# Division of the first ring of row-tile loads between the SP and Activation DMA queues

A Trainium2 kernel in raw Bass, reviewed for correctness before it was run.

## The reference

~~~python
import numpy as np
import jax
import jax.numpy as jnp
def _softmax(x, axis=-1):
    return jax.nn.softmax(x, axis=axis)
def _gelu(x):
    return jax.nn.gelu(x, approximate=True)
def _silu(x):
    return jax.nn.silu(x)
def _sigmoid(x):
    return jax.nn.sigmoid(x)
def _layernorm(x, axis=-1, eps=1e-05):
    m = jnp.mean(x, axis=axis, keepdims=True)
    v = jnp.var(x, axis=axis, keepdims=True)
    return (x - m) / jnp.sqrt(v + eps)
def _scatter_add(tgt, idx, src, axis=0):
    return tgt.at[idx].add(src)
def _segment_sum(src, seg, n):
    return jax.ops.segment_sum(src, seg, n)
kernel_name = 'mk_flamingo_gated_d1_seqx_r8_892359'
def setup_inputs(seed: int=0):
    np.random.seed(seed)
    _w = jnp.asarray
    def _rec_inputs():
        import jax
        import jax.numpy as jnp
        _rk = jax.random.key(seed)
        x = 0.5 + 0.2887 * jax.random.normal(jax.random.fold_in(_rk, 1), (4, 256, 256), jnp.float32)
        _lenS = 256 - jax.random.randint(jax.random.fold_in(_rk, 7), (4,), 0, max(1, 256 // 4) + 1, jnp.int32)
        _lenS2 = 256 - jax.random.randint(jax.random.fold_in(_rk, 8), (4,), 0, max(1, 256 // 4) + 1, jnp.int32)
        _ctx_512P = jax.random.normal(jax.random.fold_in(_rk, 11), (4, 16, 64), jnp.float32)
        _ctx_512c = jax.random.dirichlet(jax.random.fold_in(_rk, 511), 0.3 * jnp.ones((16,), jnp.float32), (4, 256))
        _ctx_512t = jnp.einsum('bsk,bkd->bsd', _ctx_512c, _ctx_512P)
        _ctx_512t = _ctx_512t * jax.lax.rsqrt(jnp.mean(jnp.square(_ctx_512t)) + 1e-12) * 0.953939
        ctx_512 = 7.22013e-05 + 1.00017 * (_ctx_512t + 0.3 * jax.random.normal(jax.random.fold_in(_rk, 611), (4, 256, 64), jnp.float32))
        _g = jax.random.normal(jax.random.fold_in(_rk, 9001), (2, 1), jnp.float32)
        _g = jnp.sign(_g) * jnp.maximum(jnp.abs(_g), 1.0) + (_g == 0) * 1.0
        g_xattn = _g[0]
        g_ffn = _g[1]
        return (x, ctx_512, g_xattn, g_ffn)
    x, ctx_512, g_xattn, g_ffn = _rec_inputs()
    def _L0_xattn_setup():
        import jax, jax.numpy as jnp
        import numpy as np
        P_ASEM = 0.6
        key = jax.random.key(seed)
        k1, k2, k3 = jax.random.split(key, 3)
        B, N, D = (8, 256, 64)
        x = jax.random.normal(k1, (B, N, D), dtype=jnp.float32)
        adj = jax.random.uniform(k2, (B, N, N), dtype=jnp.float32)
        bound = 1.0 / np.sqrt(2 * D)
        W = jax.random.uniform(k3, (1, 2 * D), dtype=jnp.float32, minval=-bound, maxval=bound)
        b = jnp.zeros((1,), dtype=jnp.float32)
        return {'x': x, 'adj': adj, 'W': W, 'b': b}
    _L0_xattn_all = _L0_xattn_setup()
    _L0_xattn_in = {k: v for k, v in _L0_xattn_all.items() if k in ('W', 'b')}
    del _L0_xattn_all
    def _L0_ffn_setup():
        import jax, jax.numpy as jnp
        import numpy as np
        H = 256
        M = 176
        E = 32
        TOPK = 6
        G = 8
        TOPK_G = 4
        SH = 2
        B, S = (1, 128)
        key = jax.random.key(seed)
        ks = jax.random.split(key, 9)
        sc = 0.02
        return {'x': jax.random.normal(ks[0], (B, S, H), dtype=jnp.float32), 'w_router': jax.random.normal(ks[1], (H, E), dtype=jnp.float32) * sc, 'corr_bias': jax.random.normal(ks[2], (E,), dtype=jnp.float32) * 0.1, 'gate_w': jax.random.normal(ks[3], (E, H, M), dtype=jnp.float32) * sc, 'up_w': jax.random.normal(ks[4], (E, H, M), dtype=jnp.float32) * sc, 'down_w': jax.random.normal(ks[5], (E, M, H), dtype=jnp.float32) * sc, 'sh_gate_w': jax.random.normal(ks[6], (H, M * SH), dtype=jnp.float32) * sc, 'sh_up_w': jax.random.normal(ks[7], (H, M * SH), dtype=jnp.float32) * sc, 'sh_down_w': jax.random.normal(ks[8], (M * SH, H), dtype=jnp.float32) * sc}
    _L0_ffn_all = _L0_ffn_setup()
    _L0_ffn_in = {k: v for k, v in _L0_ffn_all.items() if k in ('w_router', 'corr_bias', 'gate_w', 'up_w', 'down_w', 'sh_gate_w', 'sh_up_w', 'sh_down_w')}
    del _L0_ffn_all
    return {'x': x, 'ctx_512': ctx_512, 'g_xattn': g_xattn, 'g_ffn': g_ffn, 'L0_xattn_W': _L0_xattn_in['W'], 'L0_xattn_b': _L0_xattn_in['b'], 'L0_ffn_w_router': _L0_ffn_in['w_router'], 'L0_ffn_corr_bias': _L0_ffn_in['corr_bias'], 'L0_ffn_gate_w': _L0_ffn_in['gate_w'], 'L0_ffn_up_w': _L0_ffn_in['up_w'], 'L0_ffn_down_w': _L0_ffn_in['down_w'], 'L0_ffn_sh_gate_w': _L0_ffn_in['sh_gate_w'], 'L0_ffn_sh_up_w': _L0_ffn_in['sh_up_w'], 'L0_ffn_sh_down_w': _L0_ffn_in['sh_down_w']}
def reference(x, ctx_512, g_xattn, g_ffn, L0_xattn_W, L0_xattn_b, L0_ffn_w_router, L0_ffn_corr_bias, L0_ffn_gate_w, L0_ffn_up_w, L0_ffn_down_w, L0_ffn_sh_gate_w, L0_ffn_sh_up_w, L0_ffn_sh_down_w):
    import jax
    import jax.numpy as jnp
    def _L0_xattn_ref(x, adj, W, b):
        import jax, jax.numpy as jnp
        import numpy as np
        P_ASEM = 0.6
        D = x.shape[-1]
        Wi = W[:, :D]
        Wj = W[:, D:]
        si = jnp.einsum('bnd,d->bn', x, Wi[0])
        sj = jnp.einsum('bnd,d->bn', x, Wj[0])
        xij = jax.nn.sigmoid(si[:, :, None] + sj[:, None, :] + b[0])
        return P_ASEM * xij + (1.0 - P_ASEM) * adj
    def _L0_ffn_ref(x, w_router, corr_bias, gate_w, up_w, down_w, sh_gate_w, sh_up_w, sh_down_w):
        import jax, jax.numpy as jnp
        import numpy as np
        H = 256
        M = 176
        E = 32
        TOPK = 6
        G = 8
        TOPK_G = 4
        SH = 2
        B, S = (1, 128)
        b, s, h = x.shape
        xf = x.reshape(-1, h)
        T = xf.shape[0]
        logits = xf @ w_router
        scores = jax.nn.sigmoid(logits)
        sfc = scores + corr_bias
        grp = sfc.reshape(T, G, E // G)
        top2, _ = jax.lax.top_k(grp, 2)
        group_scores = top2.sum(-1)
        _, gidx = jax.lax.top_k(group_scores, TOPK_G)
        group_mask = jax.nn.one_hot(gidx, G, dtype=jnp.float32).sum(axis=1) > 0
        score_mask = jnp.repeat(group_mask, E // G, axis=1)
        masked = jnp.where(score_mask, sfc, -jnp.inf)
        _, topk_idx = jax.lax.top_k(masked, TOPK)
        topk_w = jnp.take_along_axis(scores, topk_idx, axis=1)
        combine = jnp.zeros((T, E), dtype=x.dtype).at[jnp.arange(T)[:, None], topk_idx].add(topk_w)
        g = jnp.einsum('th,ehm->etm', xf, gate_w)
        u = jnp.einsum('th,ehm->etm', xf, up_w)
        eo = jnp.einsum('etm,emh->eth', jax.nn.silu(g) * u, down_w)
        routed = jnp.einsum('te,eth->th', combine, eo)
        shared = jax.nn.silu(xf @ sh_gate_w) * (xf @ sh_up_w) @ sh_down_w
        return (routed + shared).reshape(b, s, h)
    x = x + jnp.tanh(g_xattn[0]) * _L0_xattn_ref(ctx_512, _layernorm(x, axis=-1), L0_xattn_W, L0_xattn_b)
    x = x + jnp.tanh(g_ffn[0]) * _L0_ffn_ref(_layernorm(x, axis=-1), L0_ffn_w_router, L0_ffn_corr_bias, L0_ffn_gate_w, L0_ffn_up_w, L0_ffn_down_w, L0_ffn_sh_gate_w, L0_ffn_sh_up_w, L0_ffn_sh_down_w)
    return x
_drawn_inputs = setup_inputs
def setup_inputs(seed=0):
    import zlib
    import numpy as np
    out = dict(_drawn_inputs(seed))
    spreads = {}
    factors = {'L0_ffn_w_router': 4.16,
     'L0_ffn_corr_bias': 3.511,
     'L0_ffn_gate_w': 2.938,
     'L0_ffn_up_w': 2.907,
     'L0_ffn_down_w': 2.915,
     'L0_ffn_sh_gate_w': 2.894,
     'L0_ffn_sh_up_w': 2.829,
     'L0_ffn_sh_down_w': 2.845}
    for name, (base, spread) in spreads.items():
        noise = np.random.default_rng([zlib.crc32(name.encode()), seed]).standard_normal(out[name].shape)
        drawn = base * np.exp(spread * noise) if base else spread * noise
        out[name] = jnp.asarray(drawn.astype(out[name].dtype))
    for name, factor in factors.items():
        out[name] = (out[name] * factor).astype(out[name].dtype)
    return out
~~~

## The kernel before

This version passed the check below.

Parts that the change does not touch are left out, as marked.

~~~python
import math
from contextlib import ExitStack
import concourse.bass as bass
from concourse import mybir
F32 = mybir.dt.float32
BF16 = mybir.dt.bfloat16
I32 = mybir.dt.int32
ALU = mybir.AluOpType
ACT = mybir.ActivationFunctionType
X = mybir.AxisListType.X
P = 128
P_ASEM = 0.6
EPS = 1e-5
TOPK = 6
GROUPS = 8
TOPK_GROUPS = 4
ROUND = 16
XRING = 8
YRING = ROUND
SUMS = 3
ABSENT = -3.0e38
CHOSEN = 3.0e38
BARRED = -1.0e30
def gated_xattn_moe(nc, x, ctx, g_xattn, g_ffn, w_adj, b_adj, w_router, corr_bias, gate_w, up_w, down_w,
                    sh_gate_w, sh_up_w, sh_down_w, out):
    B, N, H = x.shape
    D = ctx.shape[2]
    E, _, M = gate_w.shape
    T = B * N
    J = T // P
    HALVES = N // P
    K = H // P
    I = 2
    MI = M // I
    MS = sh_gate_w.shape[1]
    CHUNKS = [slice(c, min(c + P, MS)) for c in range(0, MS, P)]
    C = len(CHUNKS)
    PER = E // GROUPS
    PAIRS = T * TOPK
    TILES = (PAIRS - E) // P + E
    ROUNDS = -(-TILES // ROUND)
    LEAST = -(-PAIRS // (P * ROUND)) - 1
    ROW = H + E + 1
    PAIR = 2 * T + P
    HOME = PAIR // 4
    GROUP = J // B
    JH = J // 2
    REST = 16 * (J - JH) * TOPK
    BATCH = E // 8
    FETCH = {t: t - XRING + (t > XRING) for t in range(XRING, 2 * ROUND)}
    SEGS = 3
    SOON = E - BATCH
    FLOW = 3
    GUARDS = 8
    AHEAD = 6
    INTO = [s % SUMS for s in range(ROUND - 4)] + [0, 1, 0, 1]
    LEFT = sorted(range(SUMS), key=lambda i: max(s for s in range(ROUND) if INTO[s] == i))
    PLACED = [range(0, GROUP), range(GROUP, JH), range(JH, J)]
    with ExitStack() as stack:
        def sb(name, shape, dt=F32):
            return stack.enter_context(nc.sbuf_tensor(name, shape, dt))
        def bank(name):
            return stack.enter_context(nc.psum_tensor(name, [P, 512], F32))
        def sem(name):
            return stack.enter_context(nc.semaphore(name))
        rows_dram = nc.dram_tensor("rows_dram", [E // 2 * PAIR + P, ROW], F32, kind="Internal").ap()
        sums_dram = [nc.dram_tensor(f"sum{i}_dram", [T + P, H], F32, kind="Internal").ap() for i in range(SUMS)]
# ... lines 68 to 77 left out
        ctxT = xnT[0:D, 0, :]
        xg_own = sb("xg", [P, XRING - JH, ROW])
        xg = [xg_own[:, i, :] for i in range(XRING - JH)] + [rows[:, j, :] for j in range(JH)]
        ident = sb("ident", [P, P])
        before = sb("before", [P, P], BF16)
# ... lines 83 to 105 left out
        xc = sb("xc", [P, J])
        sib = sb("sib", [P, J])
        scores = sb("scores", [P, J, E])
        gkey = sb("gkey", [P, J, GROUPS + 8 - TOPK_GROUPS])
        gmark = sb("gmark", [P, J, GROUPS + 8 - TOPK_GROUPS])
        best = sb("best", [P, J, 8])
        key = sb("key", [P, J, E + 8 - TOPK])
        mark = sb("mark", [P, J, E + 8 - TOPK])
        chosen = sb("chosen", [P, J, E])
        chosen_b = sb("chosen_b", [P, J, E], BF16)
        row_i = sb("row_i", [P, J, 8], I32)
        counted = sb("counted", [P, 2, E])
        cnt_i = sb("cnt_i", [P, 3, E], I32)
        upto_i = sb("upto_i", [P, 3, E], I32)
        upto = sb("upto", [P, 1 + SEGS, E])
        seg = sb("seg", [P, SEGS, E])
        tend = sb("tend", [P, SEGS, E])
        tbase = sb("tbase", [P, SEGS, E])
        zero = sb("zero", [P, 1])
        past = sb("past", [P, SEGS, E])
        cur = sb("cur", [P, SEGS, E])
        picked = sb("picked", [P, 4, SEGS * E])
        found = sb("found", [P, 4])
        need = sb("need", [P, SEGS])
        limit = sb("limit", [P, 1])
        begin = sb("begin", [P, 1])
        full_at = sb("full_at", [P, 1])
        home = sb("home", [P, 1])
        tile_of = sb("tile_of", [P, 2])
        tiles = sb("tiles", [2, P], I32)
        low = sb("low", [P, P])
        lean = low
        high = sb("high", [P, P])
        round_at = sb("round_at", [1, ROUNDS - 2])
        round_is = sb("round_is", [1, ROUNDS - 2])
        last_f = sb("last_f", [1, 1])
        last_i = sb("last_i", [1, 1], I32)
        idx = sb("idx", [P, YRING], I32)
        wt = sb("wt", [P, YRING])
        sgate_flat = sgate[:, :, :].rearrange("p k m -> p (k m)")
        sg = sgate_flat[:, 0:2 * M].rearrange("p (a m) -> p a m", a=2)
        h = sgate_flat[:, 2 * M:4 * M].rearrange("p (a m) -> p a m", a=2)
        hT = sup[:, :, :].rearrange("p k m -> p (k m)")[:, 0:4 * P].rearrange("p (a k t) -> p a k t", a=2, k=2)
        xT = sdown[:, :, :].rearrange("p i c -> p (i c)")[:, 0:4 * P].rearrange("p (s k t) -> p s k t", s=2, k=K)
        y = ([xnT[:, k, s * H:(s + 1) * H] for k in range(K) for s in range(T // H)]
             + [w[:, :, :].rearrange("p j e -> p (j e)")[:, 0:H] for w in (scores, chosen, key, mark)]
             + [rows[:, j, 0:H] for j in range(JH, J)])
        ON_ROWS = YRING - (J - JH)
        late = wgu[:, E - BATCH:E, :, :, :].rearrange("p e g k m -> p (e g k m)")
        sh = late[:, 0:2 * C * GROUP * P].rearrange("p (a c t) -> p a c t", a=2, c=C)
        work = late[:, 2 * C * GROUP * P:2 * C * GROUP * P + 4 * H].rearrange("p (a c) -> p a c", a=4)
        ctx_sb = work[:, 0:2, :].rearrange("p a (b d) -> p (a b) d", d=D)
        sig = work
        sfc = comb
        pair = chosen[:, :, :].rearrange("p j e -> p (j e)").rearrange("p (a b) -> p a b", a=4)
        sums = [wgu[:, i * 4:i * 4 + 3, :, :, :].rearrange("p e g k m -> p (e g k m)")[:, 0:J * H].rearrange("p (j c) -> p j c", c=H)
                for i in range(SUMS)]
        pX = [bank(f"pX{i}") for i in range(2)]
        pG = [bank(f"pG{i}") for i in range(2)]
        pH = [bank(f"pH{i}") for i in range(2)]
        pY = [bank(f"pY{i}") for i in range(2)]
        sj_banks = [pG[0], pG[1], pY[0], pY[1]]
        si_banks, warm_bank = pX, pH[1]
        pos_banks = [pH[0][:, 2 * P:4 * P], pH[0], pH[1]]
        count_bank = pH[1][:, 4 * E:6 * E]
        tiles_bank, limit_bank = pH[0][0:2, 0:P], pH[0][:, P:2 * P]
        s_xin = [sem(f"s_xin{b}") for b in range(B)]
        s_ctx, s_wadj, s_gates, s_cb, s_wr, s_shw = (sem(n) for n in
            ("s_ctx", "s_wadj", "s_gates", "s_cb", "s_wr", "s_shw"))
        s_expw = [sem(f"s_expw{i}_{part}") for i in range(8) for part in range(3)]
        s_ready = sem("s_ready")
        s_const, s_clear = sem("s_const"), sem("s_clear")
        s_guard = [sem(f"s_guard{i}") for i in range(GUARDS)]
        s_dve, s_pool, s_table = sem("s_dve"), sem("s_pool"), sem("s_table")
        s_tanh, s_ctxT, s_ctxTc, s_wide, s_sj, s_sib = (sem(n) for n in
            ("s_tanh", "s_ctxT", "s_ctxTc", "s_wide", "s_sj", "s_sib"))
        s_var, s_rstd, s_sig, s_x1 = sem("s_var"), sem("s_rstd"), sem("s_sig"), sem("s_x1")
        s_xn, s_xnT, s_xnTc, s_logit, s_score = (sem(n) for n in ("s_xn", "s_xnT", "s_xnTc", "s_logit", "s_score"))
        s_chosen, s_pos, s_slot, s_tile_of, s_tableT, s_tiles = (sem(n) for n in
            ("s_chosen", "s_pos", "s_slot", "s_tile_of", "s_tableT", "s_tiles"))
        s_scat, s_rest, s_placed = sem("s_scat"), sem("s_rest"), sem("s_placed")
        s_shg, s_shs, s_shh, s_shy, s_shyc = (sem(n) for n in ("s_shg", "s_shs", "s_shh", "s_shy", "s_shyc"))
        s_gu, s_silu, s_h, s_hT, s_hTc, s_y, s_yc = (sem(n) for n in
            ("s_gu", "s_silu", "s_h", "s_hT", "s_hTc", "s_y", "s_yc"))
        s_xT, s_xTc, s_taken = sem("s_xT"), sem("s_xTc"), sem("s_taken")
        s_go, s_passed = sem("s_go"), sem("s_passed")
        s_load = [sem(f"s_load{i}") for i in range(XRING)]
        s_add = [sem(f"s_add{i}") for i in range(YRING)]
        s_sums = [[sem(f"s_sum{i}_{b}") for b in range(B)] for i in range(SUMS)]
        s_fin, s_out = sem("s_fin"), sem("s_out")
        x_rows = x.rearrange("b (h p) c -> p (b h) c", p=P)
        out_rows = out.rearrange("b (h p) c -> p (b h) c", p=P)
        block = stack.enter_context(nc.Block())
        def load_last(eng):
            return eng.value_load(last_i[0:1, 0:1], min_val=LEAST - 1, max_val=ROUNDS - 2) + 1
        def load(eng, t, s, all_placed=False):
            v = eng.value_load(tiles[1:2, bass.ds(t, 1)], min_val=0, max_val=4 * (E // 2 * PAIR - P) + SEGS - 1)
            at = v >> 2
            known = isinstance(t, int)
            if not all_placed:
                eng.wait_ge(s_placed, (v & 3) + 1)
                eng.sem_inc(s_passed, 1)
            if not known or t >= XRING:
                eng.wait_ge(s_xT, t - (XRING - 1))
                if not known:
                    eng.sem_inc(s_passed, 1)
                eng.wait_ge(s_taken, t - (XRING - 1))
                if not known:
                    eng.sem_inc(s_passed, 1)
            eng.dma_start(xg[s % XRING], rows_dram[bass.ds(at, P), :]).then_inc(s_load[s % XRING], 16)
        @block.sync
        def _(sp):
            def weights_there(n):
                sp.wait_ge(s_expw[n], 16)
                if n % 3 == 2:
                    sp.sem_inc(s_ready, BATCH)
            sp.dma_start(ctx_sb, ctx.rearrange("b (h p) d -> p (b h) d", p=P)).then_inc(s_ctx, 16)
            for b in range(B):
                sp.dma_start(xs[:, b * HALVES:(b + 1) * HALVES, :],
                             x_rows[:, b * HALVES:(b + 1) * HALVES, :]).then_inc(s_xin[b], 16)
            sp.dma_start(cb[:, :], corr_bias.partition_broadcast(P)).then_inc(s_cb, 16)
            sp.dma_start(wr[:, :, :], w_router.rearrange("(p k) e -> p k e", k=K)).then_inc(s_wr, 16)
            sp.dma_start(sgate[:, :, :], sh_gate_w.rearrange("(p k) m -> p k m", k=K)).then_inc(s_shw, 16)
            sp.dma_start(sup[:, :, :], sh_up_w.rearrange("(p k) m -> p k m", k=K)).then_inc(s_shw, 16)
            for i, c in enumerate(CHUNKS):
                sp.dma_start(sdown[0:c.stop - c.start, i, :], sh_down_w[c, :]).then_inc(s_shw, 16)
            def weights(i, part):
                n = 3 * i + part
                if n >= FLOW:
                    weights_there(n - FLOW)
                es = slice(i * BATCH, (i + 1) * BATCH)
                if part == 0:
                    sp.dma_start(wd[:, es, :, :].rearrange("p e i c -> p e (i c)"),
                                 down_w[es].rearrange("e (p i) c -> p e (i c)", i=I)).then_inc(s_expw[n], 16)
                else:
                    if i == 7 and part == 1:
                        sp.wait_ge(s_x1, J)
                        sp.wait_ge(s_shy, J)
                    sp.dma_start(wgu[:, es, part - 1, :, :].rearrange("p e k m -> p e (k m)"),
                                 (gate_w, up_w)[part - 1][es].rearrange("e (p k) m -> p e (k m)", k=K)).then_inc(s_expw[n], 16)
            for i in range(AHEAD):
                for part in range(3):
                    weights(i, part)
            sp.wait_ge(s_tiles, 1)
            sp.wait_ge(s_scat, 16 * JH * TOPK)
            for t in range(XRING // 2, XRING):
                load(sp, t, t)
            for i in range(AHEAD, 8):
                for part in range(3):
                    weights(i, part)
            def guard(i):
                es = slice(i * E // 2 // GUARDS, (i + 1) * E // 2 // GUARDS)
                if i >= 2:
                    sp.wait_ge(s_guard[i - 2], 16)
                sp.dma_start(rows_dram[0:E // 2 * PAIR, :].rearrange("(e q) c -> q e c", q=PAIR)[T:T + P, es, :],
                             zeros[:, :].unsqueeze(1).to_broadcast([P, E // 2 // GUARDS, ROW])).then_inc(s_guard[i], 16)
            sp.wait_ge(s_const, 3)
            for n in range(24 - FLOW, 24):
                weights_there(n)
            for i in range(GUARDS):
                guard(i)
            for i in range(GUARDS - 2, GUARDS):
                sp.wait_ge(s_guard[i], 16)
            sp.wait_ge(s_placed, 2)
            sp.sem_inc(s_placed, 1)
            last = load_last(sp)
            with sp.Fori(2, ROUNDS) as i:
                with sp.If(i < last + 1):
                    for s in range(ROUND):
                        load(sp, i * ROUND + s, s, all_placed=True)
            sp.wait_ge(s_gu, last * ROUND + ROUND)
            sp.sem_inc(s_passed, 1)
            for i in LEFT:
                for s in [s for s in range(ROUND) if INTO[s] == i]:
                    sp.wait_ge(s_add[s], (last + 1) * 16)
                    sp.sem_inc(s_passed, 1)
                for b in range(B):
                    js = slice(b * HALVES, (b + 1) * HALVES)
                    sp.dma_start(sums[i][:, js, :],
                                 sums_dram[i][0:T, :].rearrange("(j p) c -> p j c", p=P)[:, js, :]).then_inc(s_sums[i][b], 16)
            for b in range(B):
                sp.wait_ge(s_fin, b + 1)
                sp.dma_start(out_rows[:, b * HALVES:(b + 1) * HALVES, :],
                             xs[:, b * HALVES:(b + 1) * HALVES, :]).then_inc(s_out, 16)
            sp.wait_ge(s_out, 16 * B)
        @block.gpsimd
        def _(pool):
            made = [0]
            def chain(ins):
                made[0] += 1
                ins.then_inc(s_pool, 1)
                pool.wait_ge(s_pool, made[0])
            def number(to, pattern, base, channel):
                n = math.prod(size for _, size in pattern)
                chain(pool.iota(iota_i[0:to.shape[0], 0:n], pattern=pattern, base=base, channel_multiplier=channel))
                chain(pool.tensor_copy(to, iota_i[0:to.shape[0], 0:n]))
            chain(pool.memset(ident[:, :], 0.0))
            pool.affine_select(out=ident[:, :], in_=ident[:, :], compare_op=ALU.not_equal, fill=1.0,
                               base=0, pattern=[[-1, P]], channel_multiplier=1).then_inc(s_const, 1)
            pool.memset(power[:, :], -0.5)
            pool.memset(ones[:, :], 1.0)
            chain(pool.memset(before[:, :], 0.0))
            pool.affine_select(out=before[:, :], in_=before[:, :], compare_op=ALU.is_ge, fill=1.0,
                               base=0, pattern=[[-1, P]], channel_multiplier=1).then_inc(s_const, 1)
            number(part_f[:, :], [[0, 1]], 0, 1)
            number(dump_f[:, :], [[0, 1]], T, 1)
            number(region[:, :], [[PAIR, E // 2], [P + 1, 2]], T, 0)
            number(sign[:, :], [[0, E // 2], [2, 2]], -1, 0)
            number(expert[:, :], [[1, E]], 0, 0)
            number(round_at[:, :], [[ROUND, ROUNDS - 2]], 2 * ROUND, 0)
            chain(pool.iota(iota_i[:, :], pattern=[[1, P]], base=0, channel_multiplier=0))
            chain(pool.memset(zeros[:, :], 0.0))
            pool.iota(rows[:, :, H + E:ROW].bitcast(I32).rearrange("p j o -> p (j o)"), pattern=[[P, J]], base=0,
                      channel_multiplier=1).then_inc(s_const, 1)
            for i, g in enumerate((slice(0, GROUP), slice(GROUP, J))):
                pool.wait_ge(s_var, i + 1)
                pool.tensor_tensor(out=rstd[:, g], in0=rstd[:, g], in1=power[:, g], op=ALU.pow).then_inc(s_rstd, 1)
            def second_rstd(b):
                g = slice(b * GROUP, (b + 1) * GROUP)
                pool.wait_ge(s_var, b + 3)
                pool.tensor_tensor(out=rstd2[:, g], in0=rstd2[:, g], in1=power[:, g], op=ALU.pow).then_inc(s_rstd, 1)
            for b in range(2):
                second_rstd(b)
            for i in range(SUMS):
                pool.dma_start(sums_dram[i].rearrange("(j p) c -> p j c", p=P),
                               zeros[:, 0:H].unsqueeze(1).to_broadcast([P, J + 1, H])).then_inc(s_clear, 16)
            def place(j, k):
                done = s_scat if j < JH else s_rest
                pool.indirect_dma_start(rows_dram[:, :], bass.IndirectOffsetOnAxis(ap=row_i[:, j, k:k + 1], axis=0),
                                        rows[:, j, :], None).then_inc(done, 16)
            def add(t, s, i):
                prior = [n for n in range(-ROUND, s) if INTO[n % ROUND] == INTO[s]][-1]
                if isinstance(t, int) and prior < 0:
                    pool.wait_ge(s_clear, 16 * SUMS)
                else:
                    pool.wait_ge(s_add[prior % ROUND], 16 * i + (16 if prior >= 0 else 0))
                pool.wait_ge(s_yc, t + 1)
                pool.sem_inc(s_go, 1)
                pool.indirect_dma_start(sums_dram[INTO[s]][:, :], bass.IndirectOffsetOnAxis(ap=idx[:, s:s + 1], axis=0),
                                        y[s], None, compute_op=ALU.add).then_inc(s_add[s], 16)
            for j in range(JH):
                pool.wait_ge(s_slot, 1 + [j in js for js in PLACED].index(True))
                for k in range(TOPK):
                    place(j, k)
                    if j == 0 and k in (1, 3):
                        second_rstd(2 + k // 2)
            pool.wait_ge(s_slot, 3)
            pool.sem_inc(s_placed, 1)
            for j in range(JH, J):
                for k in range(TOPK):
                    place(j, k)
            pool.wait_ge(s_rest, REST)
            pool.sem_inc(s_placed, 1)
            for t in range(ROUND):
                add(t, t, 0)
            last = load_last(pool)
            with pool.Fori(1, ROUNDS) as i:
                with pool.If(i < last + 1):
                    for s in range(ROUND):
                        add(i * ROUND + s, s, i)
        @block.scalar
        def _(act):
            for c in range(2):
                act.dma_start(wij[:, c:c + 1], w_adj[:, c * D:(c + 1) * D].rearrange("o d -> d o")).then_inc(s_wadj, 16)
            act.dma_start(gates[:, 0:1], g_xattn.partition_broadcast(P)).then_inc(s_gates, 16)
            act.dma_start(gates[:, 1:2], g_ffn.partition_broadcast(P)).then_inc(s_gates, 16)
            act.dma_start(badj[:, :], b_adj.partition_broadcast(P)).then_inc(s_gates, 16)
            act.wait_ge(s_wadj, 32)
            nc.scalar.activation(tg[0:D, :], wij[:, :], ACT.Silu).then_inc(s_table, 1)
            act.wait_ge(s_table, 1)
            for c in range(2):
                act.wait_ge(s_ctxT, c + 1)
                nc.scalar.activation(ctxT[:, c * 512:(c + 1) * 512], pX[c][0:D, :], ACT.Copy).then_inc(s_ctxTc, 1)
            act.wait_ge(s_gates, 48)
            nc.scalar.activation(tg[:, :], gates[:, :], ACT.Tanh).then_inc(s_tanh, 1)
            def sigmoid(j):
                nc.scalar.activation(xs[:, j, :], xs[:, j, :], ACT.Identity, scale=xa[:, j:j + 1],
                                     bias=xc[:, j:j + 1]).then_inc(s_sig, 1)
                if j % HALVES == 0:
                    act.wait_ge(s_sj, j // HALVES + (2 if j < JH else 3))
                if j >= 4:
                    act.wait_ge(s_x1, j - 3)
                nc.scalar.activation(sig[:, j % 4, :], sj_banks[j // HALVES][:, 0:N], ACT.Tanh,
                                     bias=sib[:, j:j + 1], scale=0.5).then_inc(s_sig, 1)
            def copy_xnT(b):
                for j in range(b * GROUP, (b + 1) * GROUP):
                    act.wait_ge(s_xnT, j + 1)
                    nc.scalar.activation(xnT[:, :, j * P:(j + 1) * P],
                                         pX[j % 2][:, 0:K * P].rearrange("p (k t) -> p k t", k=K),
                                         ACT.Copy).then_inc(s_xnTc, 1)
            def score(b):
                act.wait_ge(s_logit, b + 1)
                nc.scalar.activation(scores[:, b * GROUP:(b + 1) * GROUP, :].rearrange("p j e -> p (j e)"),
                                     pH[b % 2][:, 0:GROUP * E], ACT.Tanh, scale=0.5).then_inc(s_score, 1)
            def shared_silu(u):
                b, c = u // C, u % C
                m = CHUNKS[c].stop - CHUNKS[c].start
                act.wait_ge(s_shg, u + 1)
                if b >= 2:
                    act.wait_ge(s_shy, (b - 1) * GROUP)
                nc.scalar.activation(sh[0:m, b % 2, c, :], pG[u % 2][0:m, 0:GROUP * P], ACT.Silu).then_inc(s_shs, 1)
            for j in range(4):
                if j % GROUP == 0:
                    act.wait_ge(s_sib, j // GROUP + 1)
                sigmoid(j)
            copy_xnT(0)
            sigmoid(4)
            score(0)
            sigmoid(5)
            copy_xnT(1)
            shared_silu(0)
            sigmoid(6)
            score(1)
            sigmoid(7)
            for u in (1, 2, 3):
                shared_silu(u)
            copy_xnT(2)
            score(2)
            shared_silu(4)
            copy_xnT(3)
            score(3)
            for u in range(5, 12):
                shared_silu(u)
            def copy_xT(t, par):
                act.wait_ge(s_xT, t + 1)
                nc.scalar.activation(xT[:, par, :, :].rearrange("p k t -> p (k t)"), pX[par][:, 0:K * P],
                                     ACT.Copy).then_inc(s_xTc, 1)
            def silu(t, par):
                act.wait_ge(s_gu, t + 1)
                nc.scalar.activation(sg[:, par, :], pG[par][:, 0:M], ACT.Silu).then_inc(s_silu, 1)
            def scale_y(t, s, reused, i):
                act.wait_ge(s_y, t + 1)
                act.wait_ge(s_taken, t + 1)
                if reused:
                    act.wait_ge(s_add[s], i * 16)
                if s >= ON_ROWS and not reused:
                    act.wait_ge(s_placed, 2)
                nc.scalar.activation(y[s], pY[s % 2][:, 0:H], ACT.Copy, scale=wt[:, s:s + 1]).then_inc(s_yc, 1)
            act.wait_ge(s_tiles, 1)
            act.wait_ge(s_scat, 16 * JH * TOPK)
            for t in range(XRING // 2):
                load(act, t, t)
            copy_xT(0, 0)
            copy_xT(1, 1)
            silu(0, 0)
            def turn(i, s, left=ROUND, old=2, fetch=()):
                t = i * ROUND + s
                if left > 2:
                    copy_xT(t + 2, s % 2)
                if left > 1:
                    silu(t + 1, (s + 1) % 2)
                for n in fetch:
                    load(act, n, n % ROUND)
                if s:
                    scale_y(t - 1, s - 1, old > 0, i)
                elif old:
                    scale_y(t - 1, ROUND - 1, old > 1, i - 1)
            for i in range(2):
                for s in range(ROUND):
                    turn(i, s, left=2 * ROUND, old=i, fetch=[n for n in FETCH if FETCH[n] == i * ROUND + s])
            last = load_last(act)
            with act.Fori(2, ROUNDS - 1) as i:
                with act.If(i < last):
                    for s in range(ROUND):
                        turn(i, s, left=2 * ROUND)
            for s in range(ROUND):
                turn(last, s, ROUND - s)
            scale_y(last * ROUND + (ROUND - 1), ROUND - 1, True, last)
        @block.tensor
        def _(pe):
            def keep_busy(n):
                for _ in range(n):
                    nc.tensor.matmul(warm_bank[:, 0:P], ident[:, :], ident[:, :], start=True, stop=True)
            pe.wait_ge(s_const, 1)
            keep_busy(6)
            pe.wait_ge(s_ctx, 16)
            for j in range(J):
                ins = nc.tensor.transpose(pX[j // 4][0:D, (j % 4) * P:(j % 4 + 1) * P], ctx_sb[:, j, :], ident[:, :])
                if j % 4 == 3:
                    ins.then_inc(s_ctxT, 1)
            pe.wait_ge(s_wadj, 32)
            pe.wait_ge(s_wide, 1)
            for c in range(2):
                pe.wait_ge(s_ctxTc, c + 1)
                for j in range(c * JH, (c + 1) * JH):
                    ins = nc.tensor.matmul(si_banks[c][:, j:j + 1], ctxT[:, j * P:(j + 1) * P], wij[:, 0:1], start=True, stop=True)
                ins.then_inc(s_sj, 1)
                for b in range(c * B // 2, (c + 1) * B // 2):
                    nc.tensor.matmul(sj_banks[b][:, 0:N], wj_wide[:, :],
                                     ctxT[:, b * N:(b + 1) * N], start=True, stop=True).then_inc(s_sj, 1)
            keep_busy(10)
            def router(b):
                js = range(b * GROUP, (b + 1) * GROUP)
                for j in js:
                    pe.wait_ge(s_xn, j + 1)
                    if j >= 2:
                        pe.wait_ge(s_xnTc, j - 1)
                    for k in range(K):
                        ins = nc.tensor.transpose(pX[j % 2][:, k * P:(k + 1) * P], xn[:, j, :].rearrange("t (p k) -> t k p", k=K)[:, k, :], ident[:, :])
                    ins.then_inc(s_xnT, 1)
                if b >= 2:
                    pe.wait_ge(s_score, b - 1)
                for j in js:
                    pe.wait_ge(s_xnTc, j + 1)
                    for k in range(K):
                        ins = nc.tensor.matmul(pH[b % 2][:, (j % GROUP) * E:(j % GROUP + 1) * E],
                                               xnT[:, k, j * P:(j + 1) * P], wr[:, k, :], start=(k == 0), stop=(k == K - 1))
                ins.then_inc(s_logit, 1)
            def places(b):
                pe.wait_ge(s_chosen, b + 1)
                js = PLACED[b]
                many = len(js)
                mine = chosen_b[:, js.start:js.stop, :]
                place = pos_banks[b][:, 0:many * E]
                nc.tensor.matmul(place, before[:, :], mine.rearrange("p j e -> p (j e)"), start=True, stop=False)
                for j in range(js.start):
                    nc.tensor.matmul(place.rearrange("p (j e) -> p j e", e=E), ones[:, :],
                                     chosen_b[:, j:j + 1, :].to_broadcast([P, many, E]), start=False, stop=False)
                for d in range(1, many):
                    ins = nc.tensor.matmul(pos_banks[b][:, d * E:many * E], ones[:, :],
                                           mine[:, 0:many - d, :].rearrange("p j e -> p (j e)"),
                                           start=False, stop=(d == many - 1))
                if b == 2:
                    for i, blocks in enumerate((JH, J)):
                        for j in range(blocks):
                            ins = nc.tensor.matmul(count_bank[:, i * E:(i + 1) * E], ones[:, :], chosen_b[:, j, :],
                                                   start=(j == 0), stop=(j == blocks - 1))
                ins.then_inc(s_pos, 1)
            def shared_gate_up(u):
                b, c = u // C, CHUNKS[u % C]
                m = c.stop - c.start
                if u < 2:
                    pe.wait_ge(s_sig, 4 * (u + 1))
                else:
                    pe.wait_ge(s_shh, u - 1)
                for i, w in enumerate((sgate, sup)):
                    for k in range(K):
                        ins = nc.tensor.matmul(pG[u % 2][0:m, i * GROUP * P:(i + 1) * GROUP * P], w[:, k, c],
                                               xnT[:, k, b * GROUP * P:(b + 1) * GROUP * P], start=(k == 0), stop=(k == K - 1))
                ins.then_inc(s_shg, 1)
            def shared_down(b):
                pe.wait_ge(s_shh, C * (b + 1))
                for j in range(b * GROUP, (b + 1) * GROUP):
                    if j >= 2:
                        pe.wait_ge(s_shyc, j - 1)
                    for i, c in enumerate(CHUNKS):
                        m = c.stop - c.start
                        ins = nc.tensor.matmul(pY[j % 2][:, 0:H], sh[0:m, b % 2, i, (j % GROUP) * P:(j % GROUP + 1) * P],
                                               sdown[0:m, i, :], start=(i == 0), stop=(i == C - 1))
                    ins.then_inc(s_shy, 1)
            pe.wait_ge(s_wr, 16)
            router(0)
            pe.wait_ge(s_shw, 16 * (2 + C))
            shared_gate_up(0)
            router(1)
            pe.wait_ge(s_const, 2)
            places(0)
            shared_gate_up(1)
            shared_gate_up(2)
            shared_gate_up(3)
            pe.wait_ge(s_sig, 2 * J)
            pe.wait_ge(s_slot, 1)
            shared_down(0)
            router(2)
            shared_gate_up(4)
            router(3)
            shared_gate_up(5)
            pe.wait_ge(s_score, 3)
            places(1)
            shared_gate_up(6)
            shared_down(1)
            shared_gate_up(7)
            shared_gate_up(8)
            shared_gate_up(9)
            pe.wait_ge(s_score, 4)
            places(2)
            shared_gate_up(10)
            shared_down(2)
            shared_gate_up(11)
            pe.wait_ge(s_slot, 2)
            pe.wait_ge(s_tile_of, 1)
            nc.tensor.transpose(tiles_bank, tile_of[:, :], ident[:, :])
            nc.tensor.matmul(limit_bank, limit[:, 0:1].to_broadcast([P, P]), ident[:, :], start=True, stop=False)
            nc.tensor.matmul(limit_bank, lean[:, :], ident[:, :], start=False, stop=True).then_inc(s_tableT, 1)
            shared_down(3)
            pe.wait_ge(s_tiles, 1)
# ... lines 592 to 622 left out
            def iteration(i, first=False, tiles=None):
                e = e_next = None
                for s in range(ROUND):
# ... lines 626 to 628 left out
                    if left > 2:
                        n = s + 2
                        transpose_x(n % XRING, i * (ROUND // XRING) + (n // XRING + 1), s % 2)
                    if left > 1:
                        e_next = look_up(t + 1)
# ... lines 634 to 656 left out
        def _(dve):
            made = [0]
            V = nc.vector
# ... lines 660 to 892 left out
            def take(t, s, i, used=True):
                e = dve.value_load(tiles[0:1, bass.ds(t, 1)], min_val=0, max_val=E - 1)
                dve.wait_ge(s_load[s % XRING], 16 * (ROUND // XRING) * i + (16 * (s // XRING) + 16))
                V.tensor_copy(wt[:, s:s + 1], xg[s % XRING][:, bass.ds(e + H, 1)])
                if used:
                    dve.wait_ge(s_add[s], 16 * i)
                V.tensor_scalar(idx[:, s:s + 1], xg[s % XRING][:, H + E:ROW].bitcast(I32), high[:, bass.ds(t, 1)],
                                low[:, bass.ds(t, 1)], ALU.min, ALU.max).then_inc(s_taken, 1)
            take(0, 0, 0, used=False)
# ... lines 902 to 931 left out
_INS = ['x', 'ctx_512', 'g_xattn', 'g_ffn', 'L0_xattn_W', 'L0_xattn_b', 'L0_ffn_w_router', 'L0_ffn_corr_bias',
        'L0_ffn_gate_w', 'L0_ffn_up_w', 'L0_ffn_down_w', 'L0_ffn_sh_gate_w', 'L0_ffn_sh_up_w', 'L0_ffn_sh_down_w']
_OUTS = [((4, 256, 256), 'float32')]
def kernel(**inputs):
# ... lines 936 to 941 left out
    for name in _INS:
        a = _np.ascontiguousarray(inputs[name])
        arrays[f"in_{name}_dram"] = a
        args.append(nc.dram_tensor(f"in_{name}_dram", a.shape, _mybir.dt.from_np(a.dtype), kind="ExternalInput").ap())
    for i, (shape, dtype) in enumerate(_OUTS):
        dt = _mybir.dt.from_np(_np.dtype(dtype))
        args.append(nc.dram_tensor(f"out_{i}_dram", shape, dt, kind="ExternalOutput").ap())
# ... lines 949 to 953 left out
~~~

## The change

The first eight gathered row tiles fill the `xg` ring before the expert loop starts. This version has the Activation engine issue only the first two and gives the other six to SP. The Activation engine then has fewer table reads, waits and DMA issues before it copies the first transposed tiles and runs the first SiLU. The later prefetches stay where they were.

~~~diff
--- before.py
+++ after.py
@@ -247,9 +247,9 @@
                 for part in range(3):
                     weights(i, part)
             sp.wait_ge(s_tiles, 1)
             sp.wait_ge(s_scat, 16 * JH * TOPK)
-            for t in range(XRING // 2, XRING):
+            for t in range(2, XRING):
                 load(sp, t, t)
             for i in range(AHEAD, 8):
                 for part in range(3):
                     weights(i, part)
@@ -442,9 +442,9 @@
                     act.wait_ge(s_placed, 2)
                 nc.scalar.activation(y[s], pY[s % 2][:, 0:H], ACT.Copy, scale=wt[:, s:s + 1]).then_inc(s_yc, 1)
             act.wait_ge(s_tiles, 1)
             act.wait_ge(s_scat, 16 * JH * TOPK)
-            for t in range(XRING // 2):
+            for t in range(2):
                 load(act, t, t)
             copy_xT(0, 0)
             copy_xT(1, 1)
             silu(0, 0)
~~~

## The check

The check is the build for the chip, then a run in the instruction-level simulator with its race detector on. The run must end, and the outputs must be finite and agree with the reference within bounds. The ways it can end:

A. it passes
B. a data race: two accesses to the same memory (SBUF, PSUM or DRAM) that nothing orders, a PSUM bank conflict among them
C. a semaphore race: a wait that different increments can meet, or an increment or clear that is not ordered with a wait and can change what the wait sees
D. deadlock or hang: instructions wait on each other for ever, whether the build finds the cycle, the simulator stops, or the run times out
E. NaN or inf turns up in an output or on the way
F. wrong values: finite, but they differ from the reference by more than the check allows
G. a read of memory that was never written or still holds another tile's data, or an access out of bounds
H. the build refuses the kernel: no space, an operand or instruction that the hardware rules do not allow, or a check of the builder such as low-precision accumulation
I. the chip stops the program with an error

## The review, before the run

The sizes are T = 1024, J = 8, JH = 4, XRING = 8, ROUND = 16 and E = 32. Only the issuer of tiles 2 and 3 changes. Tiles 0 and 1 stay on Activation, and 4 to 7 stay on SP.

**Coverage and counts.** `range(2)` and `range(2, XRING)` together name each of 0..7 once. Every `s_load[s]` still gets one increment of 16 from the first ring. `take` for round 0 waits for 16 when s < 8 and 32 when s >= 8, so the counts agree. `s_passed` gets the same total, and no wait on it appears in the code shown.

**SP waiting on itself (most doubtful).** `load` does `eng.wait_ge(s_placed, (v & 3) + 1)`. SP itself makes the third increment of `s_placed`, after the guards and so after these loads. A tile with segment 2 among 2..7 would therefore stop SP for ever.
- There are T * TOPK = 6144 pairs over 32 experts. Each expert leaves at most 127 pairs outside full tiles, so at least (6144 - 32 * 127) / 128 = 16.25, hence 17, tiles are full.
- If the table lists full tiles first, the first eight never need the guards, whatever the routing.
- The table builder is left out. The segment-major shapes `[P, SEGS, E]` and the existing SP loads of 4..7 fit that order. Tiles 2 and 3 precede 4..7, so they need no later segment.

**Other cycles through SP.** A wait for `s_placed` of 1 or 2 depends on Pool. Pool needs `s_slot` and its own scatters. `places(2)`, the scores and the shared weights behind them need nothing that SP issues after these loads. Weight batches 6 and 7 and the guards already stood behind tiles 4..7, which need the same or a later segment. Activation's `copy_xT(2, 0)` needs `s_xT` >= 3, so PE must have tile 2 from SP. SP does not wait for Activation's expert-loop work before issuing it.

**Destination buffers.** Slots 0..3 are `xg_own`, and slots 4..7 are `rows[:, 0..3]`. Tiles 2 and 3 go to `xg_own`, so the reuse of `rows` is unchanged. SP and Activation both wait for `s_tiles` and for `s_scat` >= 16 * 4 * 6 = 384. Work on any alias that finished before `s_tiles` is therefore ordered for SP as well.

**Slot reuse across two queues.** Tile 10 overwrites slot 2 and is issued by Activation. It waits for `s_xT` >= 3 and `s_taken` >= 3. PE and DVE reach those counts only after `s_load[2]` >= 16, which is the full completion of SP's load. Tile 11 is the same with 4. This is the pattern already used for slots 4..7, so write order, read order and the two increments of each semaphore are all ordered. No reliance on one DMA queue's order is needed.

**DRAM source.** A segment 0 tile reads rows covered by the `s_scat` wait. A segment 1 tile waits for `s_placed` >= 2, which Pool raises after `s_rest`. Full tiles do not reach the guard rows, so SP's later guard writes do not meet their reads.

**Ordering that Activation may have borrowed.** It no longer waits on the segments of tiles 2 and 3. `scale_y` into `rows[:, JH..J]` has its own `act.wait_ge(s_placed, 2)`. The other `y` writes follow `s_y` and `s_taken`. Each prefetch waits on its own segment.

**Build limits.** SP makes six straight-line `value_load` calls for the first ring instead of four. Its dynamic loop already has sixteen, and Activation has 24 prefetches, so register use is not newly stressed. Shapes, dtypes, arithmetic and PSUM use are unchanged. The two extra SP transfers may queue behind outstanding weight transfers, which costs time only.

The place that deserves the least trust is SP's `s_placed` wait, since its safety rests on the order of the unseen tile table.

A 94%, B 1.5%, C 1%, D 2%, E 0.2%, F 0.5%, G 0.3%, H 0.4%, I 0.1%.

Forecast: A

## The result

The version passed the check. It also gave the right result on a Trainium2 chip.

## An earlier try

An earlier version of this change failed with a semaphore race:

~~~text
SemaphoreRace: Pool (I-831) waits for semaphore $169 s_scat >= 16, which can be met by Pool (I-823) (incremented it to 16) and also by Pool (I-826) (incremented it to 32): on hardware the wait may pass after either.
~~~

From that version to this one:

~~~diff
--- before.py
+++ after.py
@@ -242,19 +242,19 @@
                         sp.wait_ge(s_x1, J)
                         sp.wait_ge(s_shy, J)
                     sp.dma_start(wgu[:, es, part - 1, :, :].rearrange("p e k m -> p e (k m)"),
                                  (gate_w, up_w)[part - 1][es].rearrange("e (p k) m -> p e (k m)", k=K)).then_inc(s_expw[n], 16)
             for i in range(AHEAD):
                 for part in range(3):
                     weights(i, part)
             sp.wait_ge(s_tiles, 1)
             sp.wait_ge(s_scat, 16 * JH * TOPK)
-            for t in range(XRING // 2, XRING):
+            for t in range(2, XRING):
                 load(sp, t, t)
             for i in range(AHEAD, 8):
                 for part in range(3):
                     weights(i, part)
             def guard(i):
                 es = slice(i * E // 2 // GUARDS, (i + 1) * E // 2 // GUARDS)
                 if i >= 2:
                     sp.wait_ge(s_guard[i - 2], 16)
                 sp.dma_start(rows_dram[0:E // 2 * PAIR, :].rearrange("(e q) c -> q e c", q=PAIR)[T:T + P, es, :],
@@ -325,21 +325,18 @@
                 pool.wait_ge(s_var, b + 3)
                 pool.tensor_tensor(out=rstd2[:, g], in0=rstd2[:, g], in1=power[:, g], op=ALU.pow).then_inc(s_rstd, 1)
             for b in range(2):
                 second_rstd(b)
             for i in range(SUMS):
                 pool.dma_start(sums_dram[i].rearrange("(j p) c -> p j c", p=P),
                                zeros[:, 0:H].unsqueeze(1).to_broadcast([P, J + 1, H])).then_inc(s_clear, 16)
             def place(j, k):
                 done = s_scat if j < JH else s_rest
-                sent = (j % JH) * TOPK + k
-                if sent >= 2:
-                    pool.wait_ge(done, 16 * (sent - 1))
                 pool.indirect_dma_start(rows_dram[:, :], bass.IndirectOffsetOnAxis(ap=row_i[:, j, k:k + 1], axis=0),
                                         rows[:, j, :], None).then_inc(done, 16)
             def add(t, s, i):
                 prior = [n for n in range(-ROUND, s) if INTO[n % ROUND] == INTO[s]][-1]
                 if isinstance(t, int) and prior < 0:
                     pool.wait_ge(s_clear, 16 * SUMS)
                 else:
                     pool.wait_ge(s_add[prior % ROUND], 16 * i + (16 if prior >= 0 else 0))
                 pool.wait_ge(s_yc, t + 1)
@@ -440,19 +437,19 @@
                 act.wait_ge(s_y, t + 1)
                 act.wait_ge(s_taken, t + 1)
                 if reused:
                     act.wait_ge(s_add[s], i * 16)
                 if s >= ON_ROWS and not reused:
                     act.wait_ge(s_placed, 2)
                 nc.scalar.activation(y[s], pY[s % 2][:, 0:H], ACT.Copy, scale=wt[:, s:s + 1]).then_inc(s_yc, 1)
             act.wait_ge(s_tiles, 1)
             act.wait_ge(s_scat, 16 * JH * TOPK)
-            for t in range(XRING // 2):
+            for t in range(2):
                 load(act, t, t)
             copy_xT(0, 0)
             copy_xT(1, 1)
             silu(0, 0)
             def turn(i, s, left=ROUND, old=2, fetch=()):
                 t = i * ROUND + s
                 if left > 2:
                     copy_xT(t + 2, s % 2)
                 if left > 1:
~~~

## Which parts matter

Each of these was run through the same check:

- the change without its part at lines 251 to 251 (from `for t in range(XRING // 2, XRING):`) of the kernel before: deadlocked ("DeadlockException: Deadlock detected! / simulate(): machine quiescent with 13 timeline(s) still parked — deadlock: /   core 0 I-1373: parked on SemWait { wait: SyncWait { sync_type: semaphore, id: 184, ant_name: Some("s_xT"), wait_mode: sem_ge_imm, wait_value: Some(3), wait_reg: None }, receive_overhead_ns: 8 }")
- the change without its part at lines 446 to 446 (from `for t in range(XRING // 2):`) of the kernel before: failed with a data race ("RaceCondition: Single-core race (core 0) / WRITE(xg) without proper synchronization with prior op WRITE(xg) that updates s_load2 to 16, but this WRITE only waited on s_load2 >= 0. Both are SDMA packets (numbered per (queue, engine) ring, over the whole run, in the order their producers registered them): prior is packets on HWDGE queue of SP (qSPDynamicHW) engines 0,1,2,3,4,5,6,7,8,9,10,11,12,13,14,15 (#30 on engine 0); current is packets on HWDGE queue of Activation (qActDynamicHW) engines 0,1,2,3,4,5,6,7,8,9,10,11,12,13,14,15 (#7 on engine 0): different")

## Why

**Each first tile has one issuer.** With XRING = 8, `for t in range(2, XRING):` on SP gives tiles 2 to 7 and `for t in range(2):` on Activation gives tiles 0 and 1. Each `s_load[0..7]` therefore gets exactly one +16 from the first ring. `take` waits for `16 * (s // XRING) + 16` in round 0, which is 16 for slots 0 to 7. The two edits are one change, as the runs with a part left out show.

- **Only the Activation edit (a gap).** SP then loads 4 to 7 and Activation loads 0 and 1, so nobody loads tiles 2 and 3. In Activation's order, `copy_xT(2, 0)` in `turn(0, 0)` waits for `s_xT` >= 3. The next load into slot 2 is tile 10. `FETCH[10]` is 3, so Activation issues it in `turn(0, 3)`, after that wait. The third `s_xT` increment needs tile 2 in slot 2, and every later load into that slot itself waits for `s_xT` at 3 or more. The run deadlocked with an instruction parked on `s_xT` at 3. The message does not name the engine, but this wait fits.
- **Only the SP edit (an overlap).** SP loads 2 to 7 and Activation loads 0 to 3, so tiles 2 and 3 are written twice. For t < XRING, `load` waits on neither `s_xT` nor `s_taken`, so nothing orders the two writes. The run reported a WRITE(xg) race on `s_load2`, prior on the SP queue, current on the Activation queue.

**Reuse of a slot across queues.** Tile 10 goes into slot 2 from Activation after `eng.wait_ge(s_xT, t - (XRING - 1))` and the same wait on `s_taken`, both for 3. `take` reaches the third `s_taken` only after `s_load[2]` is 16. Completed reads, not queue order, thus separate SP's write from Activation's.

**Source rows.** Both engines wait for `s_scat` at 16 * JH * TOPK = 384. The 24 scatters of the first half raise it by 16 each, so only all of them can meet the wait.

The earlier try had a partial wait on that semaphore. At `sent` = 2, with two scatters already issued, Pool waited for 16, and the tool named two increments that could meet it. The Trainium skill's page "DMA: Bandwidth & Descriptors" gives the reason: with two DMAs in flight on one semaphore, engine completions of the second can fill the count for the first. This version has no such wait. That failure says nothing about the load split, because the earlier version still split the loads four and four.

**SP waiting on itself.** SP's loads stand before the guards, and the guards before its own `sp.sem_inc(s_placed, 1)`. A tile among 2 to 7 that needed `s_placed` = 3 would stop SP for ever. At least ceil((6144 - 32 * 127) / 128) = 17 tiles are full, so a table listing full tiles first keeps the first eight clear of the guards. The order of the table is in lines left out. The pass shows only that no such stop occurred on the input checked; other inputs were not run. The old code had the same exposure for tiles 4 to 7.

Whether the new split is faster is not shown.

## On a chip

This version also gave the right result on a Trainium2 chip, so the pass leaves open mainly other routings and timings, which were not run. Across the two issuing queues the order rests on full completion counts and consumer semaphores in the code. The DMA page of the Trainium skill says that queue order alone would not give it.

## The review in hindsight

The forecast was right. The deciding step was the first count, that the two ranges "together name each of 0..7 once", followed by matching one increment of 16 per slot to the wait in `take`. Both runs with a part left out broke exactly there, one by a gap and one by an overlap.

The step on slot reuse was also sound: it used `s_xT` and `s_taken` at 3 for tile 10 and explicitly declined to rely on one queue's order. The self-wait of SP on `s_placed` was named as the least trusted place, and its dependence on an unseen table was stated. The lower bound of 17 full tiles is correct arithmetic and holds for any routing; that the first eight tiles need no guards rests on the table order as well.

No real flaw affects the verdict. The review did not spell out what `load` leaves unguarded for t < XRING, which is why an overlap of the ranges would race rather than merely waste a transfer.

## What to carry to other kernels

When work is moved from one issuing engine to another, add up both lists and check that each item appears exactly once: here a gap deadlocked and an overlap raced. Check separately that a later reuse of the buffer waits for the consumers of the moved load, since issue order does not order the writes of DMAs, on one queue or on two. Do not throttle several DMAs in flight with partial counts on one shared semaphore; the earlier try failed on that, while the wait for the full total stands.
